# A change to a kernel

A Trainium2 kernel in raw Bass for eight cores. Each change is traced through the code before it is run; then its result is given, and at the end why.

## The inputs

The reference program's inputs, by name, type and shape, before any split over the cores:

~~~text
dense_ctx: float32 [1024, 16]
ids: int32 [1024, 32]
tbl_0: float32 [125000, 64]
tbl_1: float32 [1000, 64]
tbl_2: float32 [125000, 64]
tbl_3: float32 [12500, 64]
tbl_4: float32 [125000, 64]
tbl_5: float32 [12500, 64]
tbl_6: float32 [1250, 64]
tbl_7: float32 [1000, 64]
tbl_8: float32 [12500, 64]
tbl_9: float32 [1000, 64]
tbl_10: float32 [12500, 64]
tbl_11: float32 [1000, 64]
tbl_12: float32 [12500, 64]
tbl_13: float32 [1250, 64]
tbl_14: float32 [1250, 64]
tbl_15: float32 [12500, 64]
tbl_16: float32 [12500, 64]
tbl_17: float32 [1000, 64]
tbl_18: float32 [12500, 64]
tbl_19: float32 [1250, 64]
tbl_20: float32 [1250, 64]
tbl_21: float32 [1000, 64]
tbl_22: float32 [1250, 64]
tbl_23: float32 [1250, 64]
tbl_24: float32 [1250, 64]
tbl_25: float32 [1250, 64]
tbl_26: float32 [1000, 64]
tbl_27: float32 [1000, 64]
tbl_28: float32 [1000, 64]
tbl_29: float32 [1000, 64]
tbl_30: float32 [1000, 64]
tbl_31: float32 [1000, 64]
W_top1: float32 [512, 512]
b_top1: float32 [512]
W_top2: float32 [512, 256]
b_top2: float32 [256]
W_top3: float32 [256, 1]
L0_rec_W: float32 [496, 64, 64]
~~~

## The kernel

This version passes the check below.

~~~python
from contextlib import ExitStack
from typing import NamedTuple
import concourse.bass as bass
from concourse import mybir
FP32 = mybir.dt.float32
INT32 = mybir.dt.int32
ALU = mybir.AluOpType
ACT = mybir.ActivationFunctionType
AXIS = mybir.AxisListType
CORES = 8
BATCH, FIELDS, DIM, DENSE = 1024, 32, 64, 16
HID1, HID2 = 512, 256
PART = 128
ROWS = BATCH // CORES
PAIRS = FIELDS * (FIELDS - 1) // 2
FEATURES = PAIRS + DENSE
KT = FEATURES // PART
O1 = HID1 // PART
O2 = HID2 // PART
BANK = 512
BANK_PAIRS = BANK // DIM
BLOCKS = FIELDS // 2
assert ROWS == PART and FEATURES == KT * PART
COLUMN_PARTS = (0, 2)
PICK_PAIRS = ((30, 31), (28, 29), (26, 27), (17, 21))
LATE_TABLES, LATE_STEP = 2, 2
CHUNK, CHUNKS, SHIFT = 4, 250, 2
GROUPS = 2
HOLDERS = CHUNKS // GROUPS
SPLIT = 112
UNPAUSED, PAUSE = 3, 470
RING = 3
PROD_RING = 8
MOVED_BLOCK = 8
ROW_FULL = ((8, 0),)
ROW_ACT = 4
SUM_LAG = 1
Z_LAG = 4
QUADS, QUAD = 4, 32
TILE_PIECES = PART // 2
ADD_LAG = RING
W_FIRST, W_CHUNK = (6,), 8
EARLY_TURNS = 6
GATHER_BOUND = 9
FILL_BLOCKS = range(8, 11)
TURN_AHEAD = 1
COPY_AHEAD = 2
PICKS = [f for pair in PICK_PAIRS for f in pair]
PICKED = len(PICKS)
PICK_FIRST = min(PICKS)
SMALL = FIELDS - PICK_FIRST
GATHERED = [f for f in reversed(range(FIELDS)) if f not in PICKS]
def pair_row(i, j):
    return i * (2 * FIELDS - i - 1) // 2 + j - i - 1
class Step:
    def __init__(self, number, block, j, count, pieces, banks, fields, column):
        self.number, self.block, self.j, self.count, self.pieces = number, block, j, count, pieces
        self.banks, self.fields, self.column = banks, fields, column
        self.near = fields is not None
        self.act = 0 if column else min(ROW_ACT, count) if count == BANK_PAIRS and not self.near else count
        self.places = []
        self.base = None
    def pairs_of_bank(self, bank):
        if self.near:
            return [pair_row(f - 1, f) for f in self.fields]
        return [pair_row(2 * self.block + bank, self.j + k) for k in range(self.count)]
def near_step(number, block, blocks):
    fields = [2 * m + 1 for m in sorted(blocks)]
    return Step(number, block, None, len(fields), [(0, 0, f - 1, f, 1) for f in fields], 1, fields, False)
def by_columns(block, number, count):
    if count < BANK_PAIRS:
        return block in COLUMN_PARTS
    return (block, number) not in ROW_FULL
class Piece(NamedTuple):
    step: int
    bank: int
    n: int
    quad: int
    tile: int
    q: int
def plan():
    steps = []
    for m in reversed(range(BLOCKS)):
        if m == 0:
            steps.append(near_step(len(steps), 0, (0, 1)))
        for n, j in enumerate(range(2 * m + 2, FIELDS, BANK_PAIRS)):
            count = min(BANK_PAIRS, FIELDS - j)
            half = 1 if m == MOVED_BLOCK and n == 0 else 0
            steps.append(Step(len(steps), m, j, count, [(0, half, 2 * m, j, count), (1, 1, 2 * m + 1, j, count)], 2, None,
                              by_columns(m, n, count)))
        if m == MOVED_BLOCK:
            steps.append(near_step(len(steps), m, range(MOVED_BLOCK, BLOCKS)))
        if m == 2:
            steps.append(near_step(len(steps), m, range(2, MOVED_BLOCK)))
    halves, features = ([], []), []
    for step in steps:
        for bank, half, i, j, count in step.pieces:
            step.places.append(len(halves[half]))
            halves[half].extend(pair_row(i, j + k) for k in range(count))
        if not step.column:
            step.base = len(features)
            for bank in range(step.banks):
                features += step.pairs_of_bank(bank)
    assert len(halves[0]) == len(halves[1]) == PAIRS // 2
    assert sorted(halves[0] + halves[1]) == list(range(PAIRS))
    features += range(PAIRS, FEATURES)
    columns = [step.number for step in steps if step.column]
    groups = [tuple(columns[n:n + 2]) for n in range(0, len(columns), 2)]
    pieces, filled = [], [0, 0]
    for group in groups:
        first = 0 if filled[0] <= filled[1] else 1
        those = []
        for s, side in zip(group, (first, 1 - first)):
            for n in range(steps[s].count // 2):
                those += [Piece(s, bank, n, 2 * side + bank, *divmod(filled[side] + n, QUAD // 2)) for bank in range(2)]
            filled[side] += steps[s].count // 2
        pieces += sorted(those, key=lambda p: (p.tile, p.q, p.quad))
    assert len(pieces) % TILE_PIECES == 0 and filled[0] == filled[1] and len(features) % PART == 0
    assert all(a.tile <= b.tile for a, b in zip(pieces, pieces[1:]))
    return halves, steps, features, pieces, groups
HALVES, STEPS, FEATURES_OF_Z, PIECES, GROUPS_OF_TWO = plan()
HALF_PAIRS = PAIRS // 2
NSTEPS = len(STEPS)
ROW_STEPS = [s for s, step in enumerate(STEPS) if not step.column]
COLUMN_STEPS = [s for s, step in enumerate(STEPS) if step.column]
DVE_SUMS = [s for s in ROW_STEPS if STEPS[s].act < STEPS[s].count]
ZT = len(PIECES) // TILE_PIECES
LAST_PIECES = [PIECES[TILE_PIECES * (k + 1) - 1] for k in range(ZT)]
ADDED_GROUPS = [g for g in GROUPS_OF_TWO if not any(p.step in g for p in LAST_PIECES)]
ZK = len(FEATURES_OF_Z) // PART
assert ZT + ZK == KT
def w1_loads():
    loads = []
    for s, step in enumerate(STEPS):
        for bank in range(step.banks):
            rows = step.pairs_of_bank(bank)
            if step.column:
                p = next(p for p in PIECES if p.step == s and p.bank == bank)
                loads.append((ZK + p.tile, QUAD * p.quad + 2 * p.q, step.count, rows[0]))
                continue
            at = step.base + bank * step.count
            for k in range(step.count):
                tile, part = divmod(at + k, PART)
                if k and not step.near and part:
                    loads[-1] = loads[-1][:2] + (loads[-1][2] + 1, loads[-1][3])
                else:
                    loads.append((tile, part, 1, rows[k]))
    loads.append((ZK - 1, PART - DENSE, DENSE, PAIRS))
    assert sum(n for _, _, n, _ in loads) == FEATURES
    return loads
W1_LOADS = w1_loads()
def group_of(s):
    return next(g for g in GROUPS_OF_TWO if s in g)
def first_step(m):
    return next(s for s, step in enumerate(STEPS) if step.block == m)
def fill_columns(s):
    step = STEPS[s]
    if s == 0 or step.near and step.block == MOVED_BLOCK:
        return 384
    return 256 if step.block in FILL_BLOCKS and s == first_step(step.block) else 0
def last_step_of_z(k):
    return max(s for s in ROW_STEPS if STEPS[s].base < PART * (k + 1))
def w_loads():
    ends, at = [], 0
    for n in W_FIRST:
        at += n
        ends.append(at)
    while at < HALF_PAIRS:
        at = min(at + W_CHUNK, HALF_PAIRS)
        ends.append(at)
    return list(zip([0] + ends, ends))
W_LOADS = w_loads()
def load_of(place):
    return next(n for n, (first, end) in enumerate(W_LOADS) if first <= place < end)
def transposes():
    uses = [(0, "x", BLOCKS - 1)]
    for m in reversed(range(BLOCKS - 1)):
        at = first_step(m)
        uses.append((at if m >= BLOCKS - GATHER_BOUND else at - TURN_AHEAD, "x", m))
    uses += [(min(last_step_of_z(k) + Z_LAG, NSTEPS), "z", k) for k in range(ZK)]
    return sorted(uses, key=lambda u: u[0])
TRANSPOSES = transposes()
FIELD_USE = {m: u for u, (_, what, m) in enumerate(TRANSPOSES) if what == "x"}
TILE_USE = {k: u for u, (_, what, k) in enumerate(TRANSPOSES) if what == "z"}
def turn_bank(u):
    return u % 2 if u < EARLY_TURNS else 0
def freed_by(u):
    return max((v for v in range(u) if turn_bank(v) == turn_bank(u)), default=None)
def act_copies():
    copies = [(at, "turn", u) for u, (at, _, _) in enumerate(TRANSPOSES)]
    for k in range(ZT):
        copies.append((min(group_of(LAST_PIECES[k].step)[-1] + ADD_LAG + 1, NSTEPS + 1), "tile", k))
    return sorted(copies, key=lambda c: c[0])
COPIES = act_copies()
def build(nc, ids, dense, tables, W, W_top1, b_top1, W_top2, b_top2, W_top3, y):
    with ExitStack() as ctx:
        def sb(name, shape, dt=FP32):
            return ctx.enter_context(nc.sbuf_tensor(name, shape, dt))
        def ps(name, shape):
            return ctx.enter_context(nc.psum_tensor(name, shape, FP32))
        def sem(name):
            return ctx.enter_context(nc.semaphore(name))
        assert all(tables[f].shape[0] == CHUNK * CHUNKS for f in PICKS) and CHUNK == 4 == 1 << SHIFT
        ids_sb = sb("ids_sb", [PART, FIELDS], INT32)
        parts = sb("parts", [PART, 2, SMALL], INT32)
        parts_f = sb("parts_f", [PART, 2, SMALL])
        chunk_of = sb("chunk_of", [PART, GROUPS])
        place_of = sb("place_of", [PART, CHUNK])
        mask = sb("mask", [PART, SMALL, CHUNK])
        whole = sb("whole", [PART, PICKED, GROUPS, CHUNK * DIM])
        hot = sb("hot", [PART, PICKED, GROUPS, ROWS])
        rows = sb("rows", [PART, FIELDS, DIM])
        x_stat = sb("x_stat", [PART, BLOCKS, ROWS])
        x_moved = sb("x_moved", [PART, ROWS])
        w = sb("w", [PART, HALF_PAIRS * DIM])
        prod = sb("prod", [PART, PROD_RING, 2, BANK_PAIRS, DIM])
        z = sb("z", [PART, PART * ZK])
        zT = sb("zT", [PART, KT, ROWS])
        adder = sb("adder", [PART, 2 * QUAD - 2])
        h1T = sb("h1T", [PART, O1, ROWS])
        h2T = sb("h2T", [PART, O2, ROWS])
        w1 = sb("w1", [PART, KT, HID1])
        w2 = sb("w2", [PART, O1, HID2])
        w3 = sb("w3", [PART, O2])
        b1 = sb("b1", [PART, O1])
        b2 = sb("b2", [PART, O2])
        ident = sb("ident", [PART, PART])
        y_sb = sb("y_sb", [1, ROWS])
        pause = sb("pause", [PART, len(GATHERED) - UNPAUSED, PAUSE])
        left = ps("left", [PART, RING, 2, BANK_PAIRS, DIM])
        turned = ps("turned", [PART, 2, BANK // ROWS, ROWS])
        ends = left[:, :, :, :, :].rearrange("p r h n e -> p r h (n e)")[:, :, :, 0:ROWS]
        h1_acc = [ends[:, (NSTEPS + o // 2) % RING, o % 2, :] for o in range(O1)]
        h2_slot = (NSTEPS + 2) % RING
        h2_acc = ends[:, h2_slot, :, :]
        zt_acc = turned[:, 1, :, :]
        y_acc = turned[0:1, 0, 0, :]
        spread = [turned[:, 0, :, :], turned[:, 1, :, :]]
        spread += [left[:, r, 1, :, :].rearrange("p n e -> p (n e)").rearrange("p (n b) -> p n b", b=ROWS) for r in (2, 1)]
        spread = [bank[0:HOLDERS, 0:2, :] for bank in spread]
        found_banks = ((0, 0), (0, 1), (1, 0), (2, 0))
        found = [left[:, r, h, :, :].rearrange("p (f q) e -> p f q e", q=CHUNK) for r, h in found_banks]
        ids_in, ids_split, ids_cast = sem("ids_in"), sem("ids_split"), sem("ids_cast")
        chunk_numbers, place_numbers = sem("chunk_numbers"), sem("place_numbers")
        whole_in = [sem(f"whole_in{n}") for n in range(PICKED)]
        spread_ready, hot_made, mask_made = sem("spread_ready"), sem("hot_made"), sem("mask_made")
        found_ready, masked, halved_pick, picked = sem("found_ready"), sem("masked"), sem("halved_pick"), sem("picked")
        fields_in = [sem(f"fields_in{m}") for m in range(GATHERED[0] // 2 + 1)]
        w_in = [sem(f"w_in{n}") for n in range(len(W_LOADS))]
        w1_in, w2_in, w3_in = sem("w1_in"), sem("w2_in"), sem("w3_in")
        dense_in, b1_in, b2_in = sem("dense_in"), sem("b1_in"), sem("b2_in")
        ident_zeroed, ident_made = sem("ident_zeroed"), sem("ident_made")
        turned_ready, turned_copied = sem("turned_ready"), sem("turned_copied")
        left_ready, prod_ready = sem("left_ready"), sem("prod_ready")
        adder_zeroed, adder_made = sem("adder_zeroed"), sem("adder_made")
        added, tile_ready, tile_copied = sem("added"), sem("tile_ready"), sem("tile_copied")
        act_summed, dve_summed = sem("act_summed"), sem("dve_summed")
        h1_ready = [sem(f"h1_ready{o}") for o in range(O1)]
        h1_relu = [sem(f"h1_relu{o}") for o in range(O1)]
        h2_ready = sem("h2_ready")
        h2_relu = [sem(f"h2_relu{t}") for t in range(O2)]
        y_added, y_ready, y_out = sem("y_added"), sem("y_ready"), sem("y_out")
        def table(n):
            return tables[PICKS[n]].rearrange("(r g q) d -> r g (q d)", g=GROUPS, q=CHUNK)
        def row_steps(s):
            return sum(t <= s for t in ROW_STEPS)
        def wait_added(engine, s):
            t = max((t for t in COLUMN_STEPS if t <= s), default=None)
            group = next((g for g in GROUPS_OF_TWO if t in g), None)
            if group in ADDED_GROUPS:
                engine.wait_ge(added, ADDED_GROUPS.index(group) + 1)
            elif group is not None:
                engine.wait_ge(tile_ready, next(k for k, p in enumerate(LAST_PIECES) if p.step in group) + 1)
        def dve_sums(s):
            return sum(t <= s for t in DVE_SUMS)
        block = ctx.enter_context(nc.Block())
        @block.sync
        def _(sp):
            sp.dma_start(ids_sb[:, :], ids).then_inc(ids_in, 16)
            def load_tables(those):
                for n in those:
                    sp.dma_start(whole[0:SPLIT, n, :, :], table(n)[0:SPLIT, :, :]).then_inc(whole_in[n], 16)
            load_tables(range(PICKED - LATE_TABLES))
            for n, (first, end) in enumerate(W_LOADS):
                if n == 2:
                    load_tables(range(PICKED - LATE_TABLES, PICKED))
                cols = slice(DIM * first, DIM * end)
                sp.dma_start(w[:, cols], W[:, cols]).then_inc(w_in[n], 16)
            for tile, part, count, row in W1_LOADS:
                sp.dma_start(w1[part:part + count, tile, :], W_top1[row:row + count, :]).then_inc(w1_in, 16)
            sp.dma_start(w2[:, :, :], W_top2.rearrange("(k p) n -> p k n", p=PART)).then_inc(w2_in, 16)
            sp.wait_ge(y_ready, 1)
            sp.dma_start(y.rearrange("b a -> a b"), y_sb[:, :]).then_inc(y_out, 16)
            sp.wait_ge(y_out, 16)
        @block.gpsimd
        def _(pool):
            nc.gpsimd.memset(ident[:, :], 0.0).then_inc(ident_zeroed, 1)
            pool.wait_ge(ident_zeroed, 1)
            nc.gpsimd.affine_select(out=ident[:, :], in_=ident[:, :], compare_op=ALU.not_equal, fill=1.0,
                                    base=0, pattern=[[-1, PART]], channel_multiplier=1).then_inc(ident_made, 1)
            nc.gpsimd.iota(chunk_of[:, :], pattern=[[1, GROUPS]], base=0, channel_multiplier=GROUPS,
                           allow_small_or_imprecise_dtypes=True).then_inc(chunk_numbers, 1)
            nc.gpsimd.iota(place_of[:, :], pattern=[[1, CHUNK]], base=0, channel_multiplier=0,
                           allow_small_or_imprecise_dtypes=True).then_inc(place_numbers, 1)
            pool.wait_ge(ids_in, 16)
            for n, f in enumerate(GATHERED):
                if n >= UNPAUSED:
                    nc.gpsimd.memset(pause[:, n - UNPAUSED, :], 0.0)
                nc.gpsimd.indirect_dma_start(
                    rows[:, f, :], None, tables[f][:, :],
                    bass.IndirectOffsetOnAxis(ap=ids_sb[:, f:f + 1], axis=0),
                ).then_inc(fields_in[f // 2], 16)
        @block.tensor
        def _(pe):
            def free_bank(u):
                if freed_by(u) is not None:
                    pe.wait_ge(turned_copied, freed_by(u) + 1)
            def turn_fields(m, u):
                gathered = sum(f // 2 == m for f in GATHERED)
                if gathered:
                    pe.wait_ge(fields_in[m], 16 * gathered)
                for p, pair in enumerate(PICK_PAIRS):
                    if m in (pair[0] // 2, pair[1] // 2):
                        pe.wait_ge(picked, p + 1)
                free_bank(u)
                nc.tensor.transpose(turned[:, turn_bank(u), 0, :],
                                    rows[:, 2 * m:2 * m + 2, :].rearrange("p f d -> p (f d)"),
                                    ident[:, :]).then_inc(turned_ready, 1)
            def turn_tile(k, u):
                s = last_step_of_z(k)
                pe.wait_ge(act_summed, row_steps(s))
                if dve_sums(s):
                    pe.wait_ge(dve_summed, dve_sums(s))
                if k == ZK - 1:
                    pe.wait_ge(dense_in, 16)
                free_bank(u)
                nc.tensor.transpose(turned[:, turn_bank(u), 0, :], z[:, PART * k:PART * k + PART],
                                    ident[:, :]).then_inc(turned_ready, 1)
            def add_group(group):
                pe.wait_ge(prod_ready, group[-1] + 1)
                pe.wait_ge(adder_made, 2)
                those = [p for p in PIECES if p.step in group]
                for p in those:
                    if p.tile and p is PIECES[TILE_PIECES * p.tile]:
                        pe.wait_ge(tile_copied, p.tile)
                    last = nc.tensor.matmul(zt_acc[QUAD * p.quad:QUAD * p.quad + QUAD, p.tile, :],
                                            adder[:, QUAD - 2 - 2 * p.q:2 * QUAD - 2 - 2 * p.q],
                                            prod[:, p.step % PROD_RING, p.bank, 2 * p.n:2 * p.n + 2, :]
                                            .rearrange("p n b -> p (n b)"),
                                            start=(p.q == 0), stop=(p.q == QUAD // 2 - 1), skip_group_check=True)
                last.then_inc(added if group in ADDED_GROUPS else tile_ready, 1)
            def add_tile(k, outs):
                if k < ZK:
                    pe.wait_ge(turned_copied, TILE_USE[k] + 1)
                else:
                    pe.wait_ge(tile_copied, k - ZK + 1)
                for o in outs:
                    last = nc.tensor.matmul(h1_acc[o], w1[:, k, PART * o:PART * o + PART], zT[:, k, :],
                                            start=(k == 0), stop=(k == KT - 1))
                    if k == KT - 1:
                        last.then_inc(h1_ready[o], 1)
            def find_pair(p):
                for n in (2 * p, 2 * p + 1):
                    pe.wait_ge(hot_made, n // 2 + 1)
                    pe.wait_ge(whole_in[n], 32)
                    for g in range(GROUPS):
                        last = nc.tensor.matmul(found[n // 2][:, n % 2, :, :].rearrange("p q e -> p (q e)"),
                                                hot[0:HOLDERS, n, g, :], whole[0:HOLDERS, n, g, :],
                                                start=(g == 0), stop=(g == GROUPS - 1), skip_group_check=True)
                    last.then_inc(found_ready, 1)
            def fill(slot, columns):
                nc.tensor.matmul(left[:, slot, 0, :, :].rearrange("p n e -> p (n e)")[:, 0:columns], ident[:, :],
                                 ident[:, :].unsqueeze(1).broadcast_to([PART, columns // PART, PART]), start=True, stop=True)
            pe.wait_ge(ident_made, 1)
            fill(0, BANK)
            pe.wait_ge(ids_cast, 1)
            for n, f in enumerate(PICKS):
                nc.tensor.transpose(spread[n // 2][:, n % 2, :],
                                    parts_f[:, 0, f - PICK_FIRST:f - PICK_FIRST + 1].broadcast_to([PART, HOLDERS]),
                                    ident[:, :]).then_inc(spread_ready, 1)
            for p in range(len(PICK_PAIRS) - 1):
                find_pair(p)
            loads_seen = set()
            def await_w(place, count):
                for load in sorted({load_of(place), load_of(place + count - 1)} - loads_seen):
                    pe.wait_ge(w_in[load], 16)
                    loads_seen.add(load)
            for s, step in enumerate(STEPS):
                if s == LATE_STEP:
                    find_pair(len(PICK_PAIRS) - 1)
                if s >= RING:
                    pe.wait_ge(prod_ready, s - RING + 1)
                for u, (at, what, which) in enumerate(TRANSPOSES):
                    if at == s:
                        (turn_fields if what == "x" else turn_tile)(which, u)
                for group in GROUPS_OF_TWO:
                    if group[-1] == s - ADD_LAG:
                        add_group(group)
                if s < RING:
                    pe.wait_ge(masked, max(p + 1 for p, (r, _) in enumerate(found_banks) if r == s))
                if fill_columns(s):
                    fill(s % RING, fill_columns(s))
                if s == first_step(step.block):
                    pe.wait_ge(turned_copied, FIELD_USE[step.block] + 1)
                if step.column:
                    for n in range(step.count // 2):
                        for (bank, half, i, j, count), place in zip(step.pieces, step.places):
                            await_w(place + 2 * n, 2)
                            at = slice(DIM * half, DIM * half + DIM)
                            last = nc.tensor.matmul(left[:, s % RING, bank, 2 * n:2 * n + 2, :].rearrange("p n b -> p (n b)"),
                                                    w[at, DIM * (place + 2 * n):DIM * (place + 2 * n + 2)],
                                                    x_stat[at, i // 2, :], start=True, stop=True)
                else:
                    for n, ((bank, half, i, j, count), place) in enumerate(zip(step.pieces, step.places)):
                        await_w(place, count)
                        at = slice(DIM * half, DIM * half + DIM)
                        k = n if step.near else 0
                        x = x_stat[at, i // 2, :] if half == i % 2 else x_moved[at, :]
                        last = nc.tensor.matmul(left[:, s % RING, bank, k:k + count, :].rearrange("p n e -> p (n e)"),
                                                x, w[at, DIM * place:DIM * (place + count)], start=True, stop=True)
                last.then_inc(left_ready, 1)
            def add_rest(s):
                pe.wait_ge(prod_ready, s + 1)
                for group in GROUPS_OF_TWO:
                    if group[-1] == s:
                        add_group(group)
            add_rest(NSTEPS - 3)
            pe.wait_ge(w1_in, 16 * len(W1_LOADS))
            for u, (at, what, which) in enumerate(TRANSPOSES):
                if at == NSTEPS:
                    turn_tile(which, u)
            for k in range(KT - 1):
                add_tile(k, (0, 1))
            add_rest(NSTEPS - 2)
            for k in range(KT - 1):
                add_tile(k, (2, 3))
            add_rest(NSTEPS - 1)
            add_tile(KT - 1, range(O1))
            pe.wait_ge(w2_in, 16)
            for k in range(O1):
                pe.wait_ge(h1_relu[k], 1)
                for t in range(O2):
                    last = nc.tensor.matmul(h2_acc[:, t, :], w2[:, k, PART * t:PART * t + PART], h1T[:, k, :],
                                            start=(k == 0), stop=(k == O1 - 1))
                    if k == O1 - 1:
                        last.then_inc(h2_ready, 1)
            pe.wait_ge(w3_in, 16)
            pe.wait_ge(turned_copied, len(TRANSPOSES))
            for t in range(O2):
                pe.wait_ge(h2_relu[t], 1)
                last = nc.tensor.matmul(y_acc, w3[:, t:t + 1], h2T[:, t, :], start=(t == 0), stop=(t == O2 - 1))
            last.then_inc(y_added, 1)
        @block.vector
        def _(dve):
            def pick(p):
                f0, f1 = PICK_PAIRS[p]
                dve.wait_ge(found_ready, 2 * p + 2)
                terms = prod[:, PROD_RING - 1 - p, 0, :, :].rearrange("p (f q) e -> p f q e", q=CHUNK)
                places = mask[:, f0 - PICK_FIRST:f1 - PICK_FIRST + 1:f1 - f0, :]
                nc.vector.tensor_tensor(terms, found[p], places.unsqueeze(3).broadcast_to([PART, 2, CHUNK, DIM]),
                                        ALU.mult).then_inc(masked, 1)
                dve.wait_ge(masked, p + 1)
                nc.vector.tensor_tensor(terms[:, :, 0:2, :], terms[:, :, 0:2, :], terms[:, :, 2:4, :],
                                        ALU.add).then_inc(halved_pick, 1)
                dve.wait_ge(halved_pick, p + 1)
                nc.vector.tensor_tensor(rows[:, f0:f1 + 1:f1 - f0, :], terms[:, :, 0, :],
                                        terms[:, :, 1, :], ALU.add).then_inc(picked, 1)
            def multiply(s):
                step = STEPS[s]
                dve.wait_ge(left_ready, s + 1)
                if s >= PROD_RING:
                    if row_steps(s - PROD_RING):
                        dve.wait_ge(act_summed, row_steps(s - PROD_RING))
                    if dve_sums(s - PROD_RING):
                        dve.wait_ge(dve_summed, dve_sums(s - PROD_RING))
                    wait_added(dve, s - PROD_RING)
                out = prod[:, s % PROD_RING, 0:step.banks, 0:step.count, :]
                factor = left[:, s % RING, 0:step.banks, 0:step.count, :]
                if step.near:
                    fields = rows[:, step.fields[0]:step.fields[-1] + 1:2, :]
                    nc.vector.tensor_tensor(out[:, 0, :, :], factor[:, 0, :, :], fields, ALU.mult).then_inc(prod_ready, 1)
                    return
                if step.column:
                    fields = x_stat[:, step.j // 2:(step.j + step.count) // 2, :].rearrange("p m b -> p (m b)")
                else:
                    fields = rows[:, step.j:step.j + step.count, :].rearrange("p n e -> p (n e)")
                nc.vector.tensor_tensor(out.rearrange("p h n e -> p h (n e)"), factor.rearrange("p h n e -> p h (n e)"),
                                        fields.unsqueeze(1).broadcast_to([PART, 2, step.count * DIM]),
                                        ALU.mult).then_inc(prod_ready, 1)
            def sum_rest(s):
                step = STEPS[s]
                dve.wait_ge(prod_ready, s + 1)
                out = z[:, step.base:step.base + 2 * step.count].rearrange("p (h n) -> p h n", h=2)[:, :, step.act:step.count]
                terms = prod[:, s % PROD_RING, :, step.act:step.count, :]
                nc.vector.tensor_reduce(out, terms, AXIS.X, ALU.add).then_inc(dve_summed, 1)
            nc.vector.memset(adder[:, :], 0.0).then_inc(adder_zeroed, 1)
            dve.wait_ge(adder_zeroed, 1)
            for h in range(2):
                nc.vector.memset(adder[DIM * h:DIM * h + DIM, QUAD - 2 + h:QUAD - 1 + h], 1.0).then_inc(adder_made, 1)
            dve.wait_ge(ids_in, 16)
            small = ids_sb[:, PICK_FIRST:FIELDS]
            nc.vector.tensor_scalar(parts[:, 0, :], small, SHIFT, None, ALU.logical_shift_right).then_inc(ids_split, 1)
            nc.vector.tensor_scalar(parts[:, 1, :], small, CHUNK - 1, None, ALU.bitwise_and).then_inc(ids_split, 1)
            dve.wait_ge(ids_split, 2)
            nc.vector.tensor_copy(parts_f[:, :, :], parts[:, :, :]).then_inc(ids_cast, 1)
            dve.wait_ge(ids_cast, 1)
            dve.wait_ge(place_numbers, 1)
            nc.vector.tensor_tensor(mask[:, :, :], parts_f[:, 1, :].unsqueeze(2).broadcast_to([PART, SMALL, CHUNK]),
                                    place_of[:, :].unsqueeze(1).broadcast_to([PART, SMALL, CHUNK]),
                                    ALU.is_equal).then_inc(mask_made, 1)
            dve.wait_ge(chunk_numbers, 1)
            for p in range(PICKED // 2):
                dve.wait_ge(spread_ready, 2 * p + 2)
                nc.vector.tensor_tensor(hot[0:HOLDERS, 2 * p:2 * p + 2, :, :],
                                        spread[p].unsqueeze(2).broadcast_to([HOLDERS, 2, GROUPS, ROWS]),
                                        chunk_of[0:HOLDERS, :].unsqueeze(1).unsqueeze(3).broadcast_to([HOLDERS, 2, GROUPS, ROWS]),
                                        ALU.is_equal).then_inc(hot_made, 1)
            dve.wait_ge(mask_made, 1)
            for p in range(len(PICK_PAIRS) - 1):
                pick(p)
            summed = 0
            for s in range(NSTEPS):
                if s == LATE_STEP:
                    pick(len(PICK_PAIRS) - 1)
                multiply(s)
                while summed < len(DVE_SUMS) and DVE_SUMS[summed] <= s - SUM_LAG:
                    sum_rest(DVE_SUMS[summed])
                    summed += 1
            for s in DVE_SUMS[summed:]:
                sum_rest(s)
            dve.wait_ge(b1_in, 16)
            for o in range(1, O1, 2):
                dve.wait_ge(h1_ready[o], 1)
                nc.vector.tensor_scalar(h1T[:, o, :], h1_acc[o], b1[:, o:o + 1], 0.0, ALU.add, ALU.max).then_inc(h1_relu[o], 1)
            dve.wait_ge(h2_ready, 2)
            dve.wait_ge(b2_in, 16)
            nc.vector.tensor_scalar(h2T[:, 1, :], h2_acc[:, 1, :], b2[:, 1:2], 0.0, ALU.add, ALU.max).then_inc(h2_relu[1], 1)
            dve.wait_ge(y_added, 1)
            nc.vector.tensor_copy(y_sb[:, :], y_acc).then_inc(y_ready, 1)
        @block.scalar
        def _(act):
            for n in range(PICKED):
                act.dma_start(whole[SPLIT:HOLDERS, n, :, :], table(n)[SPLIT:HOLDERS, :, :]).then_inc(whole_in[n], 16)
            act.dma_start(b1[:, :], b_top1).then_inc(b1_in, 16)
            act.dma_start(z[:, PART * ZK - DENSE:PART * ZK], dense).then_inc(dense_in, 16)
            with nc.allow_non_contiguous_dma(reason="a bias and a column, 1 KB each"):
                act.dma_start(b2[:, :], b_top2.rearrange("(t p) -> p t", p=PART)).then_inc(b2_in, 16)
                act.dma_start(w3[:, :], W_top3.rearrange("(t p) a -> p (t a)", p=PART)).then_inc(w3_in, 16)
            def copy_turned(u):
                at, what, which = TRANSPOSES[u]
                act.wait_ge(turned_ready, u + 1)
                source = turned[:, turn_bank(u), 0, :]
                if what == "z":
                    nc.scalar.copy(zT[:, which, :], source).then_inc(turned_copied, 1)
                    return
                if which == MOVED_BLOCK:
                    nc.scalar.copy(x_moved[DIM:PART, :], source[0:DIM, :])
                nc.scalar.copy(x_stat[:, which, :], source).then_inc(turned_copied, 1)
            def copy_tile(k):
                act.wait_ge(tile_ready, k + 1)
                nc.scalar.copy(zT[:, ZK + k, :], zt_acc[:, k, :]).then_inc(tile_copied, 1)
            def copy(n):
                _, what, which = COPIES[n]
                (copy_turned if what == "turn" else copy_tile)(which)
            def sum_first(s):
                step = STEPS[s]
                act.wait_ge(prod_ready, s + 1)
                for bank in range(step.banks):
                    for k in range(step.act):
                        terms = prod[:, s % PROD_RING, bank, k, :]
                        col = step.base + bank * step.count + k
                        last = nc.scalar.activation(terms, terms, ACT.Copy, accum_out=z[:, col:col + 1])
                last.then_inc(act_summed, 1)
            done = 0
            for s in range(NSTEPS):
                while done < len(COPIES) and COPIES[done][0] <= s + COPY_AHEAD and COPIES[done][0] < NSTEPS:
                    copy(done)
                    done += 1
                if s in ROW_STEPS:
                    sum_first(s)
            for n in range(done, len(COPIES)):
                copy(n)
            act.wait_ge(b1_in, 16)
            for o in range(0, O1, 2):
                act.wait_ge(h1_ready[o], 1)
                nc.scalar.activation(h1T[:, o, :], h1_acc[o], ACT.Relu, bias=b1[:, o:o + 1]).then_inc(h1_relu[o], 1)
            act.wait_ge(b2_in, 16)
            act.wait_ge(h2_ready, 1)
            nc.scalar.activation(h2T[:, 0, :], h2_acc[:, 0, :], ACT.Relu, bias=b2[:, 0:1]).then_inc(h2_relu[0], 1)
def kernel(**inputs):
    import numpy as np
    import concourse.bacc as bacc
    from concourse.bass_utils import run_bass_kernel_spmd
    nc = bacc.Bacc("TRN2", target_bir_lowering=False, num_devices=CORES)
    W = np.asarray(inputs["L0_rec_W"])
    weights = {"W": np.ascontiguousarray(np.concatenate(
        [W[half].transpose(1, 0, 2).reshape(DIM, HALF_PAIRS * DIM) for half in HALVES]))}
    weights["b_top1"] = np.ascontiguousarray(np.asarray(inputs["b_top1"]).reshape(O1, PART).T)
    for name in [f"tbl_{f}" for f in range(FIELDS)] + ["W_top1", "W_top2", "b_top2", "W_top3"]:
        weights[name] = np.ascontiguousarray(inputs[name])
    batch = {name: np.asarray(inputs[name]) for name in ("ids", "dense_ctx")}
    in_maps = [{**{f"in_{n}": a for n, a in weights.items()},
                **{f"in_{n}": np.ascontiguousarray(a[ROWS * c:ROWS * (c + 1)]) for n, a in batch.items()}}
               for c in range(CORES)]
    ap = {name: nc.dram_tensor(name, a.shape, mybir.dt.from_np(a.dtype), kind="ExternalInput").ap()
          for name, a in in_maps[0].items()}
    y = nc.dram_tensor("out_y", (ROWS, 1), FP32, kind="ExternalOutput").ap()
    build(nc, ap["in_ids"], ap["in_dense_ctx"], [ap[f"in_tbl_{f}"] for f in range(FIELDS)], ap["in_W"],
          ap["in_W_top1"], ap["in_b_top1"], ap["in_W_top2"], ap["in_b_top2"], ap["in_W_top3"], y)
    r = run_bass_kernel_spmd(nc, in_maps, core_ids=list(range(CORES)))
    return np.concatenate([r.results[c]["out_y"] for c in range(CORES)])
~~~

## The check

Each version is built for the chip and then run in the instruction-level simulator with its race detector on. The run must end, and the outputs must be finite and agree with the reference within bounds. A version can fail by a data race, a semaphore race, a deadlock, NaN or inf, wrong values, a read of memory that it has not written, or a refusal by the build. The simulator fills memory that was never written with NaN and refuses most reads of bytes that still belong to an earlier tile.

## Change 1, to the kernel above

~~~diff
--- before.py
+++ after.py
@@ -21,7 +21,6 @@
 BANK_PAIRS = BANK // DIM
 BLOCKS = FIELDS // 2
 assert ROWS == PART and FEATURES == KT * PART
-COLUMN_PARTS = (0, 2)
 PICK_PAIRS = ((30, 31), (28, 29), (26, 27), (17, 21))
 LATE_TABLES, LATE_STEP = 2, 2
 CHUNK, CHUNKS, SHIFT = 4, 250, 2
@@ -32,24 +31,34 @@
 RING = 3
 PROD_RING = 8
 MOVED_BLOCK = 8
-ROW_FULL = ((8, 0),)
-ROW_ACT = 4
-SUM_LAG = 1
-Z_LAG = 4
+COLUMN_FULL = ((7, 0), (6, 0), (5, 0), (4, 0), (3, 0), (3, 2), (2, 1), (1, 1))
+FOLD_BLOCK = 3
+FOLD_WIDTHS = (DIM // 2, DIM // 4)
+SUM_LAG = {False: 1, True: 4}
+Z_LAG = 6
 QUADS, QUAD = 4, 32
 TILE_PIECES = PART // 2
+TILE = -1
 ADD_LAG = RING
 W_FIRST, W_CHUNK = (6,), 8
 EARLY_TURNS = 6
-GATHER_BOUND = 9
+GATHER_BOUND = 8
 FILL_BLOCKS = range(8, 11)
-TURN_AHEAD = 1
+TURN_AHEAD = 2
 COPY_AHEAD = 2
 PICKS = [f for pair in PICK_PAIRS for f in pair]
 PICKED = len(PICKS)
 PICK_FIRST = min(PICKS)
 SMALL = FIELDS - PICK_FIRST
 GATHERED = [f for f in reversed(range(FIELDS)) if f not in PICKS]
+def act_share(block, number):
+    if block >= 10:
+        return 1
+    if block >= MOVED_BLOCK:
+        return 3
+    if block > FOLD_BLOCK:
+        return 5
+    return 3 if block or number % 2 else 2
 def pair_row(i, j):
     return i * (2 * FIELDS - i - 1) // 2 + j - i - 1
 class Step:
@@ -57,20 +66,18 @@
         self.number, self.block, self.j, self.count, self.pieces = number, block, j, count, pieces
         self.banks, self.fields, self.column = banks, fields, column
         self.near = fields is not None
-        self.act = 0 if column else min(ROW_ACT, count) if count == BANK_PAIRS and not self.near else count
+        self.fold = not self.near and not column and block <= FOLD_BLOCK and not (block == 0 and j + 2 * BANK_PAIRS > FIELDS)
+        self.act = 0 if column else count if self.near else min(act_share(block, number), count if count > 2 else count // 2)
         self.places = []
-        self.base = None
     def pairs_of_bank(self, bank):
         if self.near:
             return [pair_row(f - 1, f) for f in self.fields]
         return [pair_row(2 * self.block + bank, self.j + k) for k in range(self.count)]
+    def column_of(self, bank, k):
+        return FEATURES_OF_Z.index(self.pairs_of_bank(bank)[k])
 def near_step(number, block, blocks):
     fields = [2 * m + 1 for m in sorted(blocks)]
     return Step(number, block, None, len(fields), [(0, 0, f - 1, f, 1) for f in fields], 1, fields, False)
-def by_columns(block, number, count):
-    if count < BANK_PAIRS:
-        return block in COLUMN_PARTS
-    return (block, number) not in ROW_FULL
 class Piece(NamedTuple):
     step: int
     bank: int
@@ -87,23 +94,20 @@
             count = min(BANK_PAIRS, FIELDS - j)
             half = 1 if m == MOVED_BLOCK and n == 0 else 0
             steps.append(Step(len(steps), m, j, count, [(0, half, 2 * m, j, count), (1, 1, 2 * m + 1, j, count)], 2, None,
-                              by_columns(m, n, count)))
+                              (m, n) in COLUMN_FULL))
         if m == MOVED_BLOCK:
             steps.append(near_step(len(steps), m, range(MOVED_BLOCK, BLOCKS)))
         if m == 2:
             steps.append(near_step(len(steps), m, range(2, MOVED_BLOCK)))
-    halves, features = ([], []), []
+    halves = ([], [])
     for step in steps:
         for bank, half, i, j, count in step.pieces:
             step.places.append(len(halves[half]))
             halves[half].extend(pair_row(i, j + k) for k in range(count))
-        if not step.column:
-            step.base = len(features)
-            for bank in range(step.banks):
-                features += step.pairs_of_bank(bank)
     assert len(halves[0]) == len(halves[1]) == PAIRS // 2
     assert sorted(halves[0] + halves[1]) == list(range(PAIRS))
-    features += range(PAIRS, FEATURES)
+    turned = {row for step in steps if step.column for bank in range(2) for row in step.pairs_of_bank(bank)}
+    features = [row for row in range(FEATURES) if row not in turned]
     columns = [step.number for step in steps if step.column]
     groups = [tuple(columns[n:n + 2]) for n in range(0, len(columns), 2)]
     pieces, filled = [], [0, 0]
@@ -123,6 +127,7 @@
 NSTEPS = len(STEPS)
 ROW_STEPS = [s for s, step in enumerate(STEPS) if not step.column]
 COLUMN_STEPS = [s for s, step in enumerate(STEPS) if step.column]
+FOLDS = [s for s in ROW_STEPS if STEPS[s].fold]
 DVE_SUMS = [s for s in ROW_STEPS if STEPS[s].act < STEPS[s].count]
 ZT = len(PIECES) // TILE_PIECES
 LAST_PIECES = [PIECES[TILE_PIECES * (k + 1) - 1] for k in range(ZT)]
@@ -130,23 +135,19 @@
 ZK = len(FEATURES_OF_Z) // PART
 assert ZT + ZK == KT
 def w1_loads():
-    loads = []
-    for s, step in enumerate(STEPS):
-        for bank in range(step.banks):
-            rows = step.pairs_of_bank(bank)
-            if step.column:
-                p = next(p for p in PIECES if p.step == s and p.bank == bank)
-                loads.append((ZK + p.tile, QUAD * p.quad + 2 * p.q, step.count, rows[0]))
-                continue
-            at = step.base + bank * step.count
-            for k in range(step.count):
-                tile, part = divmod(at + k, PART)
-                if k and not step.near and part:
-                    loads[-1] = loads[-1][:2] + (loads[-1][2] + 1, loads[-1][3])
-                else:
-                    loads.append((tile, part, 1, rows[k]))
-    loads.append((ZK - 1, PART - DENSE, DENSE, PAIRS))
-    assert sum(n for _, _, n, _ in loads) == FEATURES
+    loads, place = [], {}
+    for at, row in enumerate(FEATURES_OF_Z):
+        place[row] = divmod(at, PART)
+    for p in PIECES:
+        rows = STEPS[p.step].pairs_of_bank(p.bank)[2 * p.n:2 * p.n + 2]
+        for h, row in enumerate(rows):
+            place[row] = (ZK + p.tile, QUAD * p.quad + 2 * p.q + h)
+    for row in range(FEATURES):
+        tile, part = place[row]
+        if loads and loads[-1][:2] == (tile, part - loads[-1][2]):
+            loads[-1] = (tile, loads[-1][1], loads[-1][2] + 1, loads[-1][3])
+        else:
+            loads.append((tile, part, 1, row))
     return loads
 W1_LOADS = w1_loads()
 def group_of(s):
@@ -155,11 +156,14 @@
     return next(s for s, step in enumerate(STEPS) if step.block == m)
 def fill_columns(s):
     step = STEPS[s]
-    if s == 0 or step.near and step.block == MOVED_BLOCK:
+    if s == 0 or step.near:
         return 384
+    if step.count <= BANK_PAIRS // 2 and step.block <= FOLD_BLOCK:
+        return 256
     return 256 if step.block in FILL_BLOCKS and s == first_step(step.block) else 0
 def last_step_of_z(k):
-    return max(s for s in ROW_STEPS if STEPS[s].base < PART * (k + 1))
+    those = FEATURES_OF_Z[PART * k:PART * (k + 1)]
+    return max(s for s in ROW_STEPS for bank in range(STEPS[s].banks) if set(STEPS[s].pairs_of_bank(bank)) & set(those))
 def w_loads():
     ends, at = [], 0
     for n in W_FIRST:
@@ -177,19 +181,22 @@
     for m in reversed(range(BLOCKS - 1)):
         at = first_step(m)
         uses.append((at if m >= BLOCKS - GATHER_BOUND else at - TURN_AHEAD, "x", m))
-    uses += [(min(last_step_of_z(k) + Z_LAG, NSTEPS), "z", k) for k in range(ZK)]
+    uses += [(min(last_step_of_z(k) + Z_LAG, NSTEPS), "z", k) for k in range(1, ZK)]
+    uses.append((NSTEPS, "z", 0))
     return sorted(uses, key=lambda u: u[0])
 TRANSPOSES = transposes()
 FIELD_USE = {m: u for u, (_, what, m) in enumerate(TRANSPOSES) if what == "x"}
 TILE_USE = {k: u for u, (_, what, k) in enumerate(TRANSPOSES) if what == "z"}
+ADDED_AT = max(g[-1] for g in GROUPS_OF_TWO) + ADD_LAG
 def turn_bank(u):
-    return u % 2 if u < EARLY_TURNS else 0
+    return u % 2 if u < EARLY_TURNS or TRANSPOSES[u][0] > ADDED_AT else 0
 def freed_by(u):
-    return max((v for v in range(u) if turn_bank(v) == turn_bank(u)), default=None)
+    v = max((v for v in range(u) if turn_bank(v) == turn_bank(u)), default=None)
+    return TILE if turn_bank(u) and u >= EARLY_TURNS and v < EARLY_TURNS else v
 def act_copies():
     copies = [(at, "turn", u) for u, (at, _, _) in enumerate(TRANSPOSES)]
     for k in range(ZT):
-        copies.append((min(group_of(LAST_PIECES[k].step)[-1] + ADD_LAG + 1, NSTEPS + 1), "tile", k))
+        copies.append((min(group_of(LAST_PIECES[k].step)[-1] + ADD_LAG, NSTEPS), "tile", k))
     return sorted(copies, key=lambda c: c[0])
 COPIES = act_copies()
 def build(nc, ids, dense, tables, W, W_top1, b_top1, W_top2, b_top2, W_top3, y):
@@ -234,7 +241,7 @@
         h2_slot = (NSTEPS + 2) % RING
         h2_acc = ends[:, h2_slot, :, :]
         zt_acc = turned[:, 1, :, :]
-        y_acc = turned[0:1, 0, 0, :]
+        y_acc = turned[0:1, 1 - turn_bank(TILE_USE[0]), 0, :]
         spread = [turned[:, 0, :, :], turned[:, 1, :, :]]
         spread += [left[:, r, 1, :, :].rearrange("p n e -> p (n e)").rearrange("p (n b) -> p n b", b=ROWS) for r in (2, 1)]
         spread = [bank[0:HOLDERS, 0:2, :] for bank in spread]
@@ -252,6 +259,7 @@
         ident_zeroed, ident_made = sem("ident_zeroed"), sem("ident_made")
         turned_ready, turned_copied = sem("turned_ready"), sem("turned_copied")
         left_ready, prod_ready = sem("left_ready"), sem("prod_ready")
+        halved, folded = sem("halved"), sem("folded")
         adder_zeroed, adder_made = sem("adder_zeroed"), sem("adder_made")
         added, tile_ready, tile_copied = sem("added"), sem("tile_ready"), sem("tile_copied")
         act_summed, dve_summed = sem("act_summed"), sem("dve_summed")
@@ -310,10 +318,21 @@
                     rows[:, f, :], None, tables[f][:, :],
                     bass.IndirectOffsetOnAxis(ap=ids_sb[:, f:f + 1], axis=0),
                 ).then_inc(fields_in[f // 2], 16)
+            for s in FOLDS:
+                pool.wait_ge(prod_ready, s + 1)
+                terms = prod[:, s % PROD_RING, :, STEPS[s].act:STEPS[s].count, :]
+                for n, width in enumerate(FOLD_WIDTHS):
+                    if n:
+                        pool.wait_ge(halved, FOLDS.index(s) + 1)
+                    fold = nc.gpsimd.tensor_tensor(terms[:, :, :, 0:width], terms[:, :, :, 0:width],
+                                                   terms[:, :, :, width:2 * width], ALU.add)
+                    fold.then_inc(folded if width == FOLD_WIDTHS[-1] else halved, 1)
         @block.tensor
         def _(pe):
             def free_bank(u):
-                if freed_by(u) is not None:
+                if freed_by(u) == TILE:
+                    pe.wait_ge(tile_copied, ZT)
+                elif freed_by(u) is not None:
                     pe.wait_ge(turned_copied, freed_by(u) + 1)
             def turn_fields(m, u):
                 gathered = sum(f // 2 == m for f in GATHERED)
@@ -356,8 +375,8 @@
                     pe.wait_ge(tile_copied, k - ZK + 1)
                 for o in outs:
                     last = nc.tensor.matmul(h1_acc[o], w1[:, k, PART * o:PART * o + PART], zT[:, k, :],
-                                            start=(k == 0), stop=(k == KT - 1))
-                    if k == KT - 1:
+                                            start=(k == ZK), stop=(k == 0))
+                    if k == 0:
                         last.then_inc(h1_ready[o], 1)
             def find_pair(p):
                 for n in (2 * p, 2 * p + 1):
@@ -419,23 +438,21 @@
                         last = nc.tensor.matmul(left[:, s % RING, bank, k:k + count, :].rearrange("p n e -> p (n e)"),
                                                 x, w[at, DIM * place:DIM * (place + count)], start=True, stop=True)
                 last.then_inc(left_ready, 1)
-            def add_rest(s):
-                pe.wait_ge(prod_ready, s + 1)
-                for group in GROUPS_OF_TWO:
-                    if group[-1] == s:
-                        add_group(group)
-            add_rest(NSTEPS - 3)
+            early = [ZK + k for k in range(ZT)] + list(reversed(range(1, ZK)))
+            pe.wait_ge(prod_ready, NSTEPS - RING + 1)
             pe.wait_ge(w1_in, 16 * len(W1_LOADS))
             for u, (at, what, which) in enumerate(TRANSPOSES):
-                if at == NSTEPS:
+                if at == NSTEPS and which:
                     turn_tile(which, u)
-            for k in range(KT - 1):
+            for k in early:
                 add_tile(k, (0, 1))
-            add_rest(NSTEPS - 2)
-            for k in range(KT - 1):
+            pe.wait_ge(prod_ready, NSTEPS - RING + 2)
+            for k in early:
                 add_tile(k, (2, 3))
-            add_rest(NSTEPS - 1)
-            add_tile(KT - 1, range(O1))
+            pe.wait_ge(prod_ready, NSTEPS)
+            fill(h2_slot, BANK)
+            turn_tile(0, TILE_USE[0])
+            add_tile(0, range(O1))
             pe.wait_ge(w2_in, 16)
             for k in range(O1):
                 pe.wait_ge(h1_relu[k], 1)
@@ -445,7 +462,8 @@
                     if k == O1 - 1:
                         last.then_inc(h2_ready, 1)
             pe.wait_ge(w3_in, 16)
-            pe.wait_ge(turned_copied, len(TRANSPOSES))
+            pe.wait_ge(turned_copied, TILE_USE[0])
+            pe.wait_ge(tile_copied, ZT)
             for t in range(O2):
                 pe.wait_ge(h2_relu[t], 1)
                 last = nc.tensor.matmul(y_acc, w3[:, t:t + 1], h2T[:, t, :], start=(t == 0), stop=(t == O2 - 1))
@@ -490,8 +508,11 @@
             def sum_rest(s):
                 step = STEPS[s]
                 dve.wait_ge(prod_ready, s + 1)
-                out = z[:, step.base:step.base + 2 * step.count].rearrange("p (h n) -> p h n", h=2)[:, :, step.act:step.count]
-                terms = prod[:, s % PROD_RING, :, step.act:step.count, :]
+                if step.fold:
+                    dve.wait_ge(folded, FOLDS.index(s) + 1)
+                first, second = step.column_of(0, step.act), step.column_of(1, step.act)
+                out = z[:, first:first + 2 * (second - first)].rearrange("p (h n) -> p h n", h=2)[:, :, 0:step.count - step.act]
+                terms = prod[:, s % PROD_RING, :, step.act:step.count, 0:FOLD_WIDTHS[-1] if step.fold else DIM]
                 nc.vector.tensor_reduce(out, terms, AXIS.X, ALU.add).then_inc(dve_summed, 1)
             nc.vector.memset(adder[:, :], 0.0).then_inc(adder_zeroed, 1)
             dve.wait_ge(adder_zeroed, 1)
@@ -523,7 +544,7 @@
                 if s == LATE_STEP:
                     pick(len(PICK_PAIRS) - 1)
                 multiply(s)
-                while summed < len(DVE_SUMS) and DVE_SUMS[summed] <= s - SUM_LAG:
+                while summed < len(DVE_SUMS) and DVE_SUMS[summed] <= s - SUM_LAG[STEPS[DVE_SUMS[summed]].fold]:
                     sum_rest(DVE_SUMS[summed])
                     summed += 1
             for s in DVE_SUMS[summed:]:
@@ -568,7 +589,7 @@
                 for bank in range(step.banks):
                     for k in range(step.act):
                         terms = prod[:, s % PROD_RING, bank, k, :]
-                        col = step.base + bank * step.count + k
+                        col = step.column_of(bank, k)
                         last = nc.scalar.activation(terms, terms, ACT.Copy, accum_out=z[:, col:col + 1])
                 last.then_inc(act_summed, 1)
             done = 0
~~~

### Trace

1. Hunks in order.
 - Constants: `COLUMN_FULL` replaces the old column rule; new fold, lag and share constants; `GATHER_BOUND` 8, `TURN_AHEAD` 2.
 - `Step`: `fold`, `act`, `column_of`; `base` is gone.
 - `plan`: z features are in ascending row order.
 - `w1_loads`, `fill_columns`, `last_step_of_z`: rewritten.
 - `transposes`, `turn_bank`, `freed_by`, `act_copies`: z tile 0 goes last, and PSUM bank 1 of `turned` is reused after the tile.
 - `y_acc`: bank choice. New semaphores `halved`, `folded`.
 - Pool: two in-place adds per fold step on `prod`.
 - PE: `free_bank`, start/stop order in `add_tile`, new tail.
 - DVE: `sum_rest`, lag per kind. ACT: z column.

2. Step list. s0..s3 are blocks 14..11; 10: s4,s5; 9: s6,s7; 8: s8,s9, near s10; 7: s11,s12; 6: s13-15; 5: s16-18; 4: s19-21; 3: s22-24; 2: s25-28, near s29; 1: s30-33; near s34; 0: s35-38. `NSTEPS`=39. Columns are 11,13,16,19,22,24,26,31, all with count 8. Groups: (11,13),(16,19),(22,24),(26,31). Pieces number 64, so ZT=1; each side fills 16. z holds 512-128=384 features, so ZK=3 and `ZT + ZK == KT`. The asserts in `plan` are met.

3. Does the z layout suit the strided DVE output? Cumulative columns: i=0..4 end at 121, i=5 at 139, i=15 at 248, i=30 at 368, then dense 368:384, which matches the DMA slice. s0 with act 1: (28,31)=364, (29,31)=366; slice 364:368, n=2, one taken. s23 with act 3: (6,19)=143, (7,19)=151; 143:159, five taken. s1: 355 and 359, end 363. A step's pairs in one bank, the near steps apart, are consecutive rows, either all kept or all turned, so each run is contiguous. The geometry holds.

4. Shares. A count of 2 gives act 1 (a near step's act is its count), so `last` in `sum_first` is always bound. The share's `number` is the global step number: s36 and s38 get 2, s35 and s37 get 3. FOLDS = 23,25,27,28,30,32,33,35,36; each has act below count, so every fold has a matching DVE sum.

5. Is a fold ordered on all sides? Pool waits `prod_ready` s+1; ACT touches only k below `act`, Pool only `act:count`. The second add reads columns 16:32 written by the first and has `pool.wait_ge(halved, FOLDS.index(s) + 1)`; the Trainium skill's GPSIMD page says consecutive Pool instructions are no barrier between cores, and this wait orders completion anyway. DVE waits `folded` before reducing 0:16. Slot reuse in `multiply(s+8)` waits `dve_summed`, which follows `folded`. Input and output of the first half coincide exactly. Operands are SBUF fp32 with three free dims, as in the `pick` multiply; no PSUM operand goes to Pool.

6. Can mixed lags break counted sums? The `while` stops at the head of `DVE_SUMS`, so sums issue in list order. The longest lag is 4, below the 8-slot ring, and any leftover is issued after the loop. At `multiply(33)` the needed sum 25 was issued after multiply(29). Counts stay meaningful.

7. Transposes. u0 is x15@0, u1 x14@0, u2..u5 are x13..x10@1,2,3,4, u6 x9@6, u7 x8@8, u8 x7@9, u9 x6@11, u10 x5@14. `last_step_of_z(2)`=10 gives u11 z2@16. Then x4@17, x3@20, x2@23, u15 x1@28, u16 x0@32. `last_step_of_z(1)`=29 (near pairs) gives u17 z1@35; u18 is z0@39. `ADDED_AT`=34.

8. Bank 1 of `turned`. Early odd turns end with u5; s4 waits `turned_copied` 6 before the first `add_group` at s=16. The last group is added at s=34. u17 is odd and late, so it takes bank 1; `freed_by(17)` finds v=5 and returns TILE, so `pe.wait_ge(tile_copied, ZT)` protects `zt_acc`. u18 takes bank 0, freed by u16. `y_acc` is bank 1, and `turned_copied >= 18` means u17 was read out. No two engines meet in that bank.

9. Could ACT and PE wait in a ring? ACT copies the tile (at 34) before `sum_first(32)`. PE at s=34 needs `prod_ready` 32, thus multiply(31), whose wait on `act_summed` needs ACT only through s23. ACT copies z1 before `sum_first(33)`; PE at 35 needs multiply(32), ACT sums through 29 and DVE sum 28, which follows multiply(32). That sum's `folded` comes from Pool, whose only waits in the fold loop are on products already issued and its own adds. z2@16 is copied at ACT s=14; PE needs sums through 10, already issued. x7@9 is copied at ACT s=7, before PE step 11 needs it. Each wait points backwards.

10. Column slots in `prod`. Group (26,31): slot 2 is reused at multiply(34), which waits `tile_ready` 1; PE adds the group at s=34 before the left matmuls of 34. Group (11,13) is added at 16, slot 3 is reused at 19. Groups two and three are added at 22 and 27, reused from 24 and 30. Removing `add_rest` loses no group: all ends plus 3 are at most 34.

11. Do fills damage live PSUM? Those in the step loop run after the slot's `prod_ready` or `masked` wait; the step's start=True matmuls then overwrite every column `multiply` reads.

12. Tail. h1 slots are 0 and 1, h2 slot 2; last users are s36, s37, s38, covered by `prod_ready` 37, 38, 39. Tile order is 3,2,1,0 with `start=(k == ZK)` and stop at 0: every accumulator starts once. `fill(h2_slot, BANK)` follows the wait for 39. `turn_tile(0, ...)` waits for all sums; ACT reaches its z0 copy after s38. `add_tile(0)` waits `turned_copied` 19.

13. w1 placement. The piece gives partition 32*quad+2q+h; the adder's one stands at column 2q+h, so rows match. Merging requires the same tile and the next partition. z tiles use `divmod(at, PART)`, where `at` is the index that `column_of` returns.

14. Are partial-tile reads of z safe? z2 covers columns 256:384, finished by s10 plus `dense_in`. During z1's read, steps from 30 write columns below 102. Disjoint bytes.

15. Space: z grows from 512 to 1536 bytes; the listed tensors total 198,088 bytes against about 212,992. No tightness.

16. Weighing: no fault was found. The riskiest new access is z1's transpose into the bank holding `zt_acc`, closed by `pe.wait_ge(tile_copied, ZT)`; next is the fold in place, closed by `dve.wait_ge(folded, FOLDS.index(s) + 1)`. The forecast is a pass.

Verdict before the run: it passes the check (chance of passing: 88 in 100).

### Result

The version passed the check. It also gave the right result on a Trainium2 chip.

## Why change 1 passed

A near version deadlocked:

~~~text
DeadlockException: Deadlock detected!
simulate(): machine quiescent with 32 timeline(s) still parked — deadlock:
  core 0 I-1225: parked on SemWait { wait: SyncWait { sync_type: semaphore, id: 173, ant_name: Some("turned_ready"), wait_mode: sem_ge_imm, wait_value: Some(18), wait_reg: None }, receive_overhead_ns: 8 }
  core 0 I-129: parked on SemWait { wait: SyncWait { sync_type: semaphore, id: 198, ant_name: Some("y_ready"), wait_mode: sem_ge_imm, wait_value: Some(1), wait_reg: None }, receive_overhead_ns: 0 }
[cut]
~~~

From that version to this one:

~~~diff
--- before.py
+++ after.py
@@ -197,5 +197,5 @@
     copies = [(at, "turn", u) for u, (at, _, _) in enumerate(TRANSPOSES)]
     for k in range(ZT):
-        copies.append((min(group_of(LAST_PIECES[k].step)[-1] + ADD_LAG + 1, NSTEPS + 1), "tile", k))
+        copies.append((min(group_of(LAST_PIECES[k].step)[-1] + ADD_LAG, NSTEPS), "tile", k))
     return sorted(copies, key=lambda c: c[0])
 COPIES = act_copies()
~~~

The easiest place to break is z tile 1's transpose, u17, sent into the `turned` bank that holds `zt_acc`. `turn_bank` gives it bank 1, because 17 is odd and its step 35 exceeds `ADDED_AT` 34. `freed_by(17)` returns `TILE`, so PE first obeys `pe.wait_ge(tile_copied, ZT)`. ACT must therefore copy the tile before it waits for u17.

The line that ensures this is the tile entry in `act_copies`. The last group is (26,31), so `ADD_LAG` places the copy at 31+3=34, ahead of u17's copy at 35.

The near version added 1. Both entries stood at 35, turns are listed first, and the stable sort kept u17 ahead. ACT then waited for `turned_ready` 18 (u17+1), PE waited for `tile_copied` 1, and each needed the other. The message shows the `turned_ready` 18 wait; PE's half is cut off there, but the code gives it: `free_bank(17)` makes PE wait for `tile_copied` 1 before it issues u17, and the one changed line removes the ring. The `y_ready` wait is only downstream.

The earlier kernel had the same `+ 1` safely: its late turns used bank 0 and `freed_by` named only earlier turns. The deciding rule comes from the code: ACT executes `COPIES` in list order, and the blocking wait comes before the copy that would release it. The chip run confirms the passing version; no chip run of the near version is shown.

The trace in hindsight. The forecast was right. Steps 8 and 9 together decided it: step 8 has the `tile_copied` wait, and step 9 has ACT copying the tile before `sum_first(32)` and z1 before `sum_first(33)`. Step 9's list of what PE needs at 35 leaves out `tile_copied`, so the ring that the near version hit was never written down, though its numbers exclude it. The recounted 39 steps, 19 turns, 384 z columns and 198,088 bytes agree. The pass settles the doubts about the folds, the z slices and the build's acceptance of the Pool operands.

To carry over. When a change makes one engine's transpose wait for another engine's copy, list that second engine's queue in issue order, ties in the sort included, and check that the releasing copy comes before any wait on the transpose.
